# A change to a kernel

A Trainium2 kernel in raw Bass. Each change is traced through the code before it is run; then its result is given, and at the end why.

## The inputs

From the reference program:

~~~python
kernel_name = 'mk_lm_tower_d1_tok_ids768_r4_1a2ed3'
~~~

The reference program's inputs, by name, type and shape:

~~~text
x: int32 [16, 128]
mask_BS_i1_0: int32 [16, 128]
L0_tok_tok_table: float32 [8000, 192]
L0_tok_pos_table: float32 [128, 192]
L0_tok_type_table: float32 [2, 192]
L0_tok_gamma: float32 [192]
L0_tok_beta: float32 [192]
L0_attn_Wq: float32 [192, 192]
L0_attn_Wk: float32 [192, 192]
L0_attn_Wv: float32 [192, 192]
L0_attn_Wo: float32 [192, 192]
L0_ffn_phi: float32 [192, 64, 1]
L0_ffn_scale: float32 [1]
L0_ffn_w1: float32 [64, 192, 768]
L0_ffn_b1: float32 [64, 768]
L0_ffn_w2: float32 [64, 768, 192]
L0_ffn_b2: float32 [64, 192]
~~~

## The kernel

This version passes the check below. Parts that the changes do not touch are left out, as marked.

~~~python
from contextlib import ExitStack
import concourse.bass as bass
from concourse import mybir
F32 = mybir.dt.float32
I32 = mybir.dt.int32
U32 = mybir.dt.uint32
ACT = mybir.ActivationFunctionType
ALU = mybir.AluOpType
AX = mybir.AxisListType
P = 128
B, S = 16, 128
D = 192
HD = D // 2
H, FD = 12, 16
HH = H // 2
NE, F = 64, 768
NC, J = 8, 2
NPAIR = NE // 2
G = 8
NG = NE // G
GP = G // 2
KT1 = 2 * D // P
KT2 = F // P
SLOTS = 2 * GP
W1C = KT1 * F
W2C = 2 * KT2 * D
SLOT = W1C + W2C
LATE = 7620
TABLES = (8000, 128, 2)
MAGIC = float(0x5F3759DF)
PROJECT = ["XT'", "QK0'", "QK1'"]
ORDER = ["S0", "S1", "V", "PV0", "XN~", "YT0", "LT~", "PV1", "YN0", "XT'", "LN~", "WO0", "YT1", "QK0'", "DT~",
         "YN1", "XS~", "WO1", "QK1'", "CT~"]
def shared_uses(order):
    turns = [s for s in order if s[-1] in "'~V"]
    return {s: (n % 2, n // 2) for n, s in enumerate(turns)}, ((len(turns) + 1) // 2, len(turns) // 2)
def tower_kernel(nc, x, types, tok_table, pos_table, type_table, gamma, beta, wq, wk, wv, wo, phi, scale,
                 w1, b1, w2, b2, out):
    with ExitStack() as ctx:
        def sb(name, cols, parts=P):
            return ctx.enter_context(nc.sbuf_tensor(name, [parts, cols], F32))
        def sem(name):
            return ctx.enter_context(nc.semaphore(name))
        ring = sb("ring", SLOTS * SLOT)
        hidden = sb("hidden", B * D)[:, :].rearrange("p (b d) -> p b d", b=B)
# ... lines 46 to 50 left out
        late = sb("late", LATE)
        def carve(tensor, at, sizes):
            views = []
            for n in sizes:
                views.append(tensor[:, at:at + n])
                at += n
            return views, at
        (slot_out, h_sb, h_t, act_t, staged0, staged1, y_sb0, y_sb1), end = carve(
            late, 0, [B * D, F, F, F, KT1 * GP * 32, KT1 * GP * 32, D, D])
# ... lines 60 to 66 left out
        def w1_slot(k):
            return ring[:, k * SLOT:k * SLOT + W1C].rearrange("p (k f) -> p k f", k=KT1)
        def w2_slot(k):
            return ring[:, k * SLOT + W1C:(k + 1) * SLOT].rearrange("p (e t d) -> p e t d", e=2, t=KT2)
        EARLY_SLOT = 6
        (probs, q_diag, xa_t, q_t, k_t, xn_t, yn_t), end = carve(
            ring, EARLY_SLOT * SLOT + W1C, [2 * H * S, H * S, 2 * J * S, 2 * J * S, 2 * J * S, 2 * J * S, 2 * S])
        assert end <= SLOTS * SLOT, end
        (ids, phi_sq, phi_w, b1_sb), _ = carve(probs, 0, [6 * S, 2 * NE, 4 * NE, F])
        (emb, emb_sum, xa, v_aug, xn, yn, pv_sb, exp_d, log_t, disp, disp_t, log_c, exp_c, comb, w_qkv, w_o, mask,
         head_mask, phi_sb, phi_n, gam, bet, small, ones), end = carve(
            late, 0, [3 * J * D, J * D, J * D, J * H * 32, J * D, D, 3 * S, P, P, P, P, J * NE, J * NE, 2 * J * NE,
                      2 * 3 * D, 2 * D, S, HH, 2 * NE, 2 * NE, D, D, 166, HD])
        assert end <= LATE, end
        emb = emb.rearrange("p (t j d) -> p t j d", t=3, j=J)
        emb_sum = emb_sum.rearrange("p (j d) -> p j d", j=J)
        xa = xa.rearrange("p (j d) -> p j d", j=J)
        xa_t = xa_t.rearrange("p (c m) -> p c m", c=2)
# ... lines 85 to 88 left out
        probs = probs.rearrange("p (u h m) -> p u h m", u=2, h=H)
        xn = xn.rearrange("p (j d) -> p j d", j=J)
# ... lines 91 to 99 left out
        phi_sb, phi_sq = (a.rearrange("p (c n) -> p c n", c=2) for a in (phi_sb, phi_sq))
        psum = ctx.enter_context(nc.psum_tensor("psum", [P, 8, 512], F32))
        PV_BANK, Y_BANK, WO_BANK, SHARED_BANK = 3, 4, 5, 6
# ... lines 103 to 112 left out
        ids_ready = sem("ids_ready")
        ids_staged = sem("ids_staged")
        gathered = sem("gathered")
        emb_summed = sem("emb_summed")
        emb_normed = sem("emb_normed")
        scaled = sem("scaled")
        hidden_ready = sem("hidden_ready")
        xa_ready = sem("xa_ready")
# ... lines 121 to 128 left out
        diag_low = sem("diag_low")
        diag_high = sem("diag_high")
        scores_done = sem("scores_done")
        squared = sem("squared")
        masked = sem("masked")
        pv_done = sem("pv_done")
        pv_copied = sem("pv_copied")
        y_turned = sem("y_turned")
# ... lines 137 to 141 left out
        xn_ready = sem("xn_ready")
# ... lines 143 to 167 left out
        y_dram = nc.dram_tensor("slot_outputs", [NE * B, D], F32, kind="Internal").ap()
        def order_of(c):
            return PROJECT if c is None else [s for s in ORDER if runs(s, c)]
        def shared(stage, c):
            uses, _ = shared_uses(order_of(c))
            bank, before = uses[stage]
            if c is None or type(c) is int and c in (0, NC):
                bodies = {None: [], 0: [None], NC: [None, 0] + [1] * (NC - 2) + [NC - 1]}[c]
                return bank, before + sum(shared_uses(order_of(k))[1][bank] for k in bodies)
            start = sum(shared_uses(order_of(k))[1][bank] for k in (None, 0))
            each = shared_uses(order_of(1))[1][bank]
            return bank, c * each + (start - each + before)
        def runs_self(c):
            return type(c) is not int or c < NC
        def runs_next(c):
            return type(c) is not int or c < NC - 1
        def runs_embed(c):
            return type(c) is not int or c < NC - 2
        def runs_prev(c):
            return type(c) is not int or c > 0
        def couples(eng, body, peeled=2):
            body(0)
            with eng.Fori(1, NC - peeled) as c:
                body(c)
            for k in range(NC - peeled, NC - 1):
                body(k)
            body(NC - 1)
            body(NC)
        def runs(stage, c):
            if "'" in stage:
                return runs_next(c)
            return runs_prev(c) if "~" in stage else runs_self(c)
        def wait_free(eng, stage, c):
            bank, before = shared(stage, c)
            eng.wait_ge(shared_free[bank], before + 1)
        def diagonal(eng, c, j, g, ready):
            b = c * J + j
            if j == 0:
                eng.wait_ge(qk_copied, 2 * c + 1)
            if not first(b):
                eng.wait_ge(scores_done, 4 * b - 2 + 2 * g)
            eng.tensor_tensor(
                q_diag[0:HD, g], q_t[0:HD, g, j * S:(j + 1) * S].unsqueeze(1).to_broadcast([HD, HH, S]),
                head_mask[0:HD, :].unsqueeze(2).to_broadcast([HD, HH, S]), ALU.mult).then_inc(ready, 1)
        def first(i):
            return type(i) is int and i == 0
        def groups(eng, group):
            group(0, 0)
            group(0, 1)
            with eng.Fori(1, NG // 2) as i:
                group(i, 0)
                group(i, 1)
        def apart(eng):
            eng.sem_inc(waits_apart, 1)
        def turn(pe, to, of, rows):
            return pe.transpose(to, of, ident[0:rows, 0:rows])
        block = ctx.enter_context(nc.Block())
        @block.sync
        def _(sp):
            raw = ids.bitcast(I32)
            sp.dma_start(raw[0:B, 0:S], x).then_inc(ids_loaded, 16)
            sp.dma_start(raw[0:B, S:2 * S], types).then_inc(ids_loaded, 16)
            sp.dma_start(gam, gamma.rearrange("(o d) -> o d", o=1).to_broadcast([P, D])).then_inc(norm_loaded, 16)
            sp.dma_start(bet, beta.rearrange("(o d) -> o d", o=1).to_broadcast([P, D])).then_inc(norm_loaded, 16)
            sp.dma_start(phi_sb[0:HD], phi.rearrange("(c p) n o -> p c (n o)", c=2)).then_inc(phi_loaded, 16)
            sp.dma_start(phi_w[0:HD, 3 * NE:3 * NE + 1],
                         scale.rearrange("(o d) -> o d", o=1).to_broadcast([HD, 1])).then_inc(phi_loaded, 16)
            sp.dma_start(b1_sb[0:NE, :], b1).then_inc(b1_loaded, 16)
            for n, w in enumerate((wq, wk, wv)):
                sp.dma_start(w_qkv[0:HD, :, n * D:(n + 1) * D],
                             w.rearrange("(c p) n -> p c n", c=2)).then_inc(wqkv_loaded, 16)
            sp.dma_start(w_o, wo.rearrange("(c p) n -> p c n", c=2)).then_inc(wo_loaded, 16)
            w1_pairs = w1.rearrange("(n e) k f -> n (e k) f", e=2).rearrange("n (k p) f -> n p k f", p=P)
            w2_pairs = w2.rearrange("(n e) (p t) d -> n p e t d", e=2, t=KT2)
            def load_w1(slot, pair):
                sp.dma_start(w1_slot(slot), pair).then_inc(w1_loaded[slot], 16)
            def load_w2(slot, pair):
                sp.dma_start(w2_slot(slot), pair).then_inc(w2_loaded[slot], 16)
            for slot in range(EARLY_SLOT + 1):
                sp.wait_ge(gathered, 16 * 3 * J * min(slot + 3, NC))
                load_w1(slot, w1_pairs[slot])
                if slot < EARLY_SLOT:
                    load_w2(slot, w2_pairs[slot])
            wait_free(sp, "CT~", NC)
            load_w1(SLOTS - 1, w1_pairs[SLOTS - 1])
            for slot in range(EARLY_SLOT, SLOTS):
                load_w2(slot, w2_pairs[slot])
            sp.dma_start(slot_out[NE:P], b2.unsqueeze(1).to_broadcast([NE, B, D])).then_inc(b2_loaded, 16)
            with sp.Fori(1, NG // 2) as i:
                for u in range(2):
                    sp.wait_ge(w1_used, 2 * i + (u - 1))
                    for slot in range(GP * u, GP * (u + 1)):
                        load_w1(slot, w1_pairs[bass.ds(i * SLOTS + slot, 1)].squeeze(0))
                    sp.wait_ge(w2_used, 2 * i + (u - 1))
                    for slot in range(GP * u, GP * (u + 1)):
                        load_w2(slot, w2_pairs[bass.ds(i * SLOTS + slot, 1)].squeeze(0))
            for i in range(2):
                sp.wait_ge(y_stored[i], 16 * (NG // 2))
            sp.dma_start(slot_out[0:NE], y_dram.rearrange("(n b) d -> n b d", b=B)).then_inc(y_loaded, 16)
            for c in range(NC):
                sp.wait_ge(added, J * (c + 1))
                sp.dma_start(out[J * c:J * (c + 1)].rearrange("b m d -> m b d"),
                             hidden[:, J * c:J * (c + 1), :]).then_inc(out_stored, 16)
            sp.wait_ge(out_stored, 16 * NC)
        @block.gpsimd
        def _(pool):
            pool.memset(ident, 0.0).then_inc(zeroed, 1)
            pool.memset(mask, 1.0).then_inc(zeroed, 1)
            pool.memset(head_mask[0:HD, :], 1.0).then_inc(zeroed, 1)
            pool.memset(ones[0:HD, :], 1.0).then_inc(consts_ready, 1)
# ... lines 278 to 282 left out
            pool.affine_select(out=head_mask[0:HD, :], in_=head_mask[0:HD, :], compare_op=ALU.is_ge, fill=0.0,
                               base=0, pattern=[[-FD, HH]], channel_multiplier=1).then_inc(zeroed, 1)
            pool.wait_ge(zeroed, 4)
            pool.affine_select(out=head_mask[0:HD, :], in_=head_mask[0:HD, :], compare_op=ALU.is_ge, fill=0.0,
                               base=FD - 1, pattern=[[FD, HH]], channel_multiplier=-1).then_inc(consts_ready, 1)
            pool.iota(odd, pattern=[[0, 1]], base=0, channel_multiplier=1).then_inc(consts_ready, 1)
            pool.memset(v_aug[:, :, :, FD:32], 1.0).then_inc(consts_ready, 1)
            pool.memset(slots_t, 0.0).then_inc(consts_ready, 1)
            pool.wait_ge(norm_loaded, 32)
            pool.wait_ge(ids_ready, 1)
            id_all = small[:, 0:3 * B].bitcast(U32).rearrange("p (t b) -> p t b", t=3)
            id_couple = small[:, 48:48 + 3 * J].bitcast(U32).rearrange("p (t j) -> p t j", t=3)
            def gather(k):
                if not first(k):
                    pool.wait_ge(emb_summed, k)
                pool.tensor_copy(id_couple, id_all[:, :, bass.ds(k * J, J)]).then_inc(ids_staged, 1)
                pool.wait_ge(ids_staged, k + 1)
                apart(pool)
                for t, table in enumerate((tok_table, pos_table, type_table)):
                    for j in range(J):
                        pool.indirect_dma_start(
                            out=emb[:, t, j, :], out_offset=None, in_=table,
                            in_offset=bass.IndirectOffsetOnAxis(ap=id_couple[:, t, j:j + 1], axis=0),
                        ).then_inc(gathered, 16)
            def scale_shift(k):
                part = hidden[:, bass.ds(k * J, J), :]
                pool.wait_ge(emb_normed, k + 1)
                pool.tensor_tensor(part, part, gam.unsqueeze(1).to_broadcast([P, J, D]), ALU.mult)\
                    .then_inc(scaled, 1)
                pool.wait_ge(scaled, k + 1)
                apart(pool)
                pool.tensor_tensor(part, part, bet.unsqueeze(1).to_broadcast([P, J, D]), ALU.add)\
                    .then_inc(hidden_ready, 1)
            def body(c):
                if not runs_self(c):
                    return
                diagonal(pool, c, 1, 1, diag_high)
                if type(c) is not int or c < NC - 3:
                    gather(c + 3)
                if runs_embed(c):
                    scale_shift(c + 2)
                if runs_next(c):
                    diagonal(pool, c + 1, 0, 1, diag_high)
# ... lines 326 to 331 left out
            couples(pool, body, peeled=3)
            wait_free(pool, "XS~", NC)
            wait_free(pool, "CT~", NC)
            def stage(i, u):
                if not first(i):
                    pool.wait_ge(w1_used, 2 * i + (u - 1))
                pool.tensor_copy(staged[u], slots_t[:, :, bass.ds(i * SLOTS + GP * u, GP), :])\
                    .then_inc(slots_staged, 1)
            groups(pool, stage)
        @block.tensor
        def _(pe):
# ... lines 343 to 367 left out
            def scores(c, j):
                b = c * J + j
                if j == 0:
                    pe.wait_ge(qk_copied, 2 * (c + 1))
                for m, (bank, g, h0, n) in enumerate([(0, 0, 0, 4), (1, 0, 4, 2), (1, 1, 0, 2), (2, 1, 2, 4)]):
                    pe.wait_ge((diag_low, diag_high)[g], b + 1)
                    if not first(b) and m != 2:
                        pe.wait_ge(squared, 3 * b + (bank - 2))
                    at = {0: 0, 1: 0, 2: 2 * S, 3: 0}[m]
                    pe.matmul(psum[:, bank, at:at + n * S], k_t[0:HD, g, j * S:(j + 1) * S],
                              q_diag[0:HD, g, h0:h0 + n, :], start=True, stop=True,
                              skip_group_check=True).then_inc(scores_done, 1)
# ... lines 380 to 392 left out
            def turn_y(c, j):
                b = c * J + j
                pe.wait_ge(pv_copied, b + 1)
                if not first(b):
                    pe.wait_ge(yn_copied, b)
                for k in range(3):
                    mm = turn(pe, psum[:, Y_BANK, k * S:(k + 1) * S], pv_sb[:, k * S:(k + 1) * S], P)
                mm.then_inc(y_turned, 1)
            def turn_yn(c, j):
                pe.wait_ge(y_normed, c * J + (j + 1))
                for k in range(2):
                    mm = turn(pe, psum[0:HD, Y_BANK, k * S:(k + 1) * S], yn[:, k * HD:(k + 1) * HD], P)
                mm.then_inc(yn_turned, 1)
            def project_out(c, j):
                b = c * J + j
                pe.wait_ge(yn_copied, b + 1)
                if not first(b):
                    pe.wait_ge(attended, b)
                for k in range(2):
                    mm = pe.matmul(psum[:, WO_BANK, 0:D], yn_t[0:HD, k, :], w_o[:, k, :],
                                   start=(k == 0), stop=(k == 1))
                mm.then_inc(wo_done, 1)
# ... lines 415 to 452 left out
            def body(c):
                for stage in ORDER:
                    if not runs(stage, c):
                        continue
                    if "'" in stage or stage == "V":
                        project(stage, c)
                    elif "~" in stage:
                        route(stage, c)
                    else:
                        attend[stage[:-1]](c, int(stage[-1]))
# ... lines 463 to 482 left out
            def group(i, u):
                g = 2 * i + u
                pe.wait_ge(slots_staged, g + 1)
                for k in range(GP):
                    pe.wait_ge(w1_loaded[GP * u + k], 16 * (i + 1))
                for kt in range(KT1):
                    for half in range(2):
                        for k in range(GP):
                            mm = pe.matmul(psum[32 * k:32 * k + 32, half, 0:F // 2], staged[u][:, kt, k, :],
                                           w1_slot(GP * u + k)[:, kt, half * (F // 2):(half + 1) * (F // 2)],
                                           start=(kt == 0), stop=(kt == KT1 - 1), skip_group_check=True)
                mm.then_inc(w1_used, 1)
                pe.wait_ge(h_copied, 2 * g + 2)
                for t in range(KT2):
                    mm = turn(pe, psum[:, 2 + t // 4, (t % 4) * P:(t % 4 + 1) * P], h_sb[:, t, :], P)
                    if t in (3, KT2 - 1):
                        mm.then_inc(h_turned, 1)
                for k in range(GP):
                    pe.wait_ge(w2_loaded[GP * u + k], 16 * (i + 1))
                if u or not first(i):
                    pe.wait_ge(y_ready, g)
                for t in range(KT2):
                    if t in (0, 4):
                        pe.wait_ge(act_ready, 2 * g + (1 if t == 0 else 2))
                    for k in range(GP):
                        mm = pe.matmul(psum[32 * k:32 * k + 32, 4, 0:2 * D], act_t[:, t, 32 * k:32 * k + 32],
                                       w2_slot(GP * u + k)[:, :, t, :], start=(t == 0), stop=(t == KT2 - 1),
                                       skip_group_check=True)
                mm.then_inc(w2_used, 1)
# ... lines 512 to 518 left out
                          start=True, stop=True).then_inc(combined, 1)
        @block.vector
        def _(dve):
            BEFORE, BODY = 94, 32
            base, done = [0], [0]
            def tick(ins):
                done[0] += 1
                ins.then_inc(vec_step, 1)
            def settle():
                dve.wait_ge(vec_step, base[0] + done[0])
            def step(ins):
                tick(ins)
                settle()
            def rsqrt(y, v, t):
                step(dve.tensor_scalar(y.bitcast(I32), v.bitcast(I32), 1, None, ALU.logical_shift_right))
                step(dve.tensor_scalar(y.bitcast(I32), y.bitcast(I32), -1.0, MAGIC, ALU.mult, ALU.add))
                for _ in range(3):
                    step(dve.scalar_tensor_tensor(out=t, in0=v, scalar=-0.5, in1=y, op0=ALU.mult, op1=ALU.mult))
                    step(dve.tensor_tensor(t, t, y, ALU.mult))
                    step(dve.scalar_tensor_tensor(out=y, in0=t, scalar=1.5, in1=y, op0=ALU.add, op1=ALU.mult))
            EMB, ATT, ROU = 0, J, 2 * J
            stats = small[:, 60:96].rearrange("p (j s) -> p j s", s=6)
# ... lines 541 to 545 left out
            def statistics(e, a, r):
                def bn(at, rows):
                    for j in range(J):
                        ins = dve.bn_stats(stats[:, at + j, :], rows(j))
                    return ins
                def row(k):
                    return lambda j: hidden[:, bass.ds(k * J + j, 1), :]
                for k, done_rows in ((e, emb_normed), (a, xa_ready), (r, xn_ready)):
                    if k is not None and not first(k):
                        dve.wait_ge(done_rows, k)
                if e is not None:
                    dve.wait_ge(gathered, 16 * 3 * J * (e + 1))
                    tick(dve.tensor_tensor(emb_sum, emb[:, 0], emb[:, 1], ALU.add))
                if a is not None:
                    dve.wait_ge(hidden_ready, a + 1)
                    apart(dve)
                    ins = bn(ATT, row(a))
                if e is not None:
                    settle()
                    dve.tensor_tensor(emb_sum, emb_sum, emb[:, 2], ALU.add).then_inc(emb_summed, 1)
                if r is not None:
                    dve.wait_ge(attended, J * (r + 1))
                    apart(dve)
                    ins = bn(ROU, row(r))
                if e is not None:
                    dve.wait_ge(emb_summed, e + 1)
                    apart(dve)
                    ins = bn(EMB, lambda j: emb_sum[:, j, :])
                step(ins)
                apart(dve)
                for at, k in ((ATT, a), (ROU, r), (EMB, e)):
                    if k is not None:
                        for j in range(J):
                            ins = dve.bn_aggr(mv[:, at + j, :], stats[:, at + j, :])
                step(ins)
                if e is not None:
                    tick(dve.tensor_scalar(vs[:, EMB:EMB + J], mv[:, EMB:EMB + J, 1], 1e-12, None, ALU.add))
                if a is not None:
                    tick(dve.tensor_scalar(vs[:, ATT:ATT + J], mv[:, ATT:ATT + J, 1], 1e-5, None, ALU.add))
                if r is not None:
                    tick(dve.tensor_scalar(vs[:, ROU:ROU + J], mv[:, ROU:ROU + J, 1], 1e-5, None, ALU.add))
                    tick(dve.tensor_scalar(vs[:, ROU + J:], mv[:, ROU:ROU + J, 1], float(D), None, ALU.mult))
                settle()
            def normalise(e, a, r, here=None):
                def rows(k, out, source, at, scale_by, ready):
                    if k is None:
                        return
                    for j in range(J):
                        ins = dve.tensor_scalar(out(j), source(j), mv[:, at + j, 0:1], scale_by(j),
                                                ALU.subtract, ALU.mult)
                    ins.then_inc(ready, 1)
                rsqrt(rs, vs, tmp)
                if here is not None:
                    diagonal(dve, here, 1, 0, diag_low)
                length, rstd_r, inverse = tmp[:, 0:J], rs[:, ROU:ROU + J], tmp[:, J:2 * J]
                if r is not None:
                    tick(dve.tensor_tensor(length, vs[:, ROU + J:], rs[:, ROU + J:], ALU.mult))
                    settle()
                    step(dve.tensor_tensor(length, length, rstd_r, ALU.mult))
                    step(dve.tensor_scalar(length, length, 1e-12, None, ALU.max))
                    tick(dve.reciprocal(inverse, length))
                    settle()
                    step(dve.tensor_tensor(rstd_r, rstd_r, inverse, ALU.mult))
                rows(r, lambda j: xn[:, j:j + 1, :], lambda j: hidden[:, bass.ds(r * J + j, 1), :], ROU,
                     lambda j: rs[:, ROU + j:ROU + j + 1], xn_ready)
                if here is not None:
                    mask_scores(here, 0)
                rows(a, lambda j: xa[:, j:j + 1, :], lambda j: hidden[:, bass.ds(a * J + j, 1), :], ATT,
                     lambda j: rs[:, ATT + j:ATT + j + 1], xa_ready)
                rows(e, lambda j: hidden[:, bass.ds(e * J + j, 1), :], lambda j: emb_sum[:, j:j + 1, :], EMB,
                     lambda j: rs[:, EMB + j:EMB + j + 1], emb_normed)
            def mask_scores(c, j):
                b = c * J + j
                for k in range(3):
                    part = probs[:, j, 4 * k:4 * k + 4, :]
                    dve.wait_ge(squared, 3 * b + (k + 1))
                    dve.scalar_tensor_tensor(out=part, in0=part, scalar=1.0,
                                             in1=mask.unsqueeze(1).to_broadcast([P, 4, S]),
                                             op0=ALU.add, op1=ALU.mult).then_inc(masked, 1)
            def normalise_y(c, j):
                dve.wait_ge(y_turned, c * J + (j + 1))
                heads = psum[:, Y_BANK, 0:3 * S].rearrange("p (h e) -> p h e", e=32)
                step(dve.tensor_scalar(den_y, heads[:, :, FD], 2e-12, None, ALU.add))
                step(dve.reciprocal(rec_y, den_y))
                dve.tensor_tensor(yn.rearrange("p (h e) -> p h e", e=FD), heads[:, :, 0:FD],
                                  rec_y.unsqueeze(2).to_broadcast([P, H, FD]), ALU.mult).then_inc(y_normed, 1)
            def add_attention(c, j):
                b = c * J + j
                dve.wait_ge(wo_done, b + 1)
                row = hidden[:, bass.ds(b, 1), :]
                dve.tensor_tensor(row, row, psum[:, WO_BANK, 0:D].unsqueeze(1), ALU.add).then_inc(attended, 1)
            def dispatch_max(c):
                bank, before = shared("LT~", c)
                dve.wait_ge(shared_full[bank], before + 1)
                dve.tensor_reduce(max_d, psum[:, SHARED_BANK + bank, 0:S], AX.X, ALU.max, negate=True)\
                    .then_inc(max_d_ready, 1)
            def dispatch_norm(c):
                dve.wait_ge(exp_d_ready, c)
                step(dve.reciprocal(rec_d, den_d))
                dve.tensor_scalar(disp, exp_d, rec_d, None, ALU.mult).then_inc(disp_ready, 1)
            def combine_max(c):
                bank, before = shared("LN~", c)
                dve.wait_ge(shared_full[bank], before + 1)
                logits = psum[:, SHARED_BANK + bank, 0:P].rearrange("p (j n) -> p j n", j=J)
                step(dve.tensor_reduce(max_c, logits, AX.X, ALU.max))
                step(dve.tensor_tensor(log_c, logits, max_c.unsqueeze(2).to_broadcast([P, J, NE]), ALU.subtract))
                dve.sem_inc(shared_free[bank], 1)
                dve.sem_inc(log_c_ready, 1)
            def combine_norm(c):
                dve.wait_ge(exp_c_ready, c)
                step(dve.tensor_reduce(den_c, exp_c, AX.X, ALU.add))
                step(dve.reciprocal(rec_c, den_c))
                dve.tensor_tensor(comb, exp_c.unsqueeze(2).to_broadcast([P, J, 2, NE]),
                                  rec_c.unsqueeze(2).unsqueeze(3).to_broadcast([P, J, 2, NE]), ALU.mult)\
                    .then_inc(comb_ready, 1)
            def body(c):
# ... lines 662 to 666 left out
                if not runs_embed(c):
                    dve.wait_ge(emb_normed, NC)
                if not runs_next(c):
                    dve.wait_ge(xa_ready, NC)
                statistics(*those)
                normalise(*those, c if here else None)
                if here:
                    mask_scores(c, 1)
                if prev:
                    dispatch_max(c)
                if here:
# ... lines 678 to 680 left out
                    combine_max(c)
                if here:
                    add_attention(c, 0)
                    normalise_y(c, 1)
                if runs_next(c):
                    diagonal(dve, c + 1, 0, 0, diag_low)
                if prev:
# ... lines 688 to 690 left out
                if type(c) is not int:
                    assert done[0] == BODY, done[0]
                    base[0], done[0] = BEFORE + (NC - 3) * BODY, 0
            dve.memset(vs, 1.0).then_inc(vec_step, 1)
            done[0] += 1
            dve.wait_ge(ids_loaded, 32)
# ... lines 697 to 706 left out
            dve.wait_ge(ids_turned, 1)
            dve.tensor_copy(small[:, 0:3 * B].bitcast(U32), psum[:, Y_BANK, 0:3 * B]).then_inc(ids_ready, 1)
            dve.wait_ge(consts_ready, 7)
            step(dve.tensor_scalar(odd, odd, 4, 1, ALU.logical_shift_right, ALU.bitwise_and))
            dve.wait_ge(phi_loaded, 32)
            dve.tensor_tensor(phi_sq[0:HD], phi_sb[0:HD], phi_sb[0:HD], ALU.mult).then_inc(phi_squared, 1)
            dve.wait_ge(phi_summed, 1)
            n2, r, t = (phi_w[0:HD, i * NE:(i + 1) * NE] for i in range(3))
# ... lines 715 to 722 left out
            dve.wait_ge(b1_turned, 1)
            dve.tensor_copy(b1_t, psum[:, PV_BANK, 0:KT2 * NE].rearrange("p (t n) -> p t n", t=KT2))\
                .then_inc(b1_ready, 1)
            for k in range(2):
                statistics(k, None, None)
                normalise(k, None, None)
                if k == 0:
                    statistics(None, 0, None)
                    normalise(None, 0, None)
                    dve.wait_ge(xa_ready, 1)
            diagonal(dve, 0, 0, 0, diag_low)
            couples(dve, body)
            def group(i, u):
                g = 2 * i + u
                dve.wait_ge(w1_used, g + 1)
                dve.tensor_copy(h_sb[:, :, P // 2:P].rearrange("p t c -> p c t"),
                                psum[:, 1, 0:F // 2].rearrange("p (c t) -> p c t", t=KT2)).then_inc(h_copied, 1)
                for part, (t0, t1) in enumerate(((0, 4), (4, KT2))):
                    dve.wait_ge(h_turned, 2 * g + (part + 1))
                    dve.tensor_tensor(
                        h_t[:, t0:t1], psum[:, 2 + part, 0:(t1 - t0) * P].rearrange("p (t e b) -> p t e b", e=G, b=B),
                        b1_t[:, t0:t1, bass.ds(g * G, G)].unsqueeze(3).to_broadcast([P, t1 - t0, G, B]),
                        ALU.add).then_inc(bias_added, 1)
                dve.wait_ge(y_low, g + 1)
                apart(dve)
                dve.copy_predicated(y_sb[u], odd.to_broadcast([P, D]), psum[:, 4, D:2 * D]).then_inc(y_ready, 1)
            dve.wait_ge(slots_staged, 1)
            groups(dve, group)
# ... lines 751 to 755 left out
        def _(act):
            def evacuate(stage, c):
                if c is not None and not runs(stage, c):
                    return
                bank, before = shared(stage, c)
                full = psum[:, SHARED_BANK + bank, :]
                act.wait_ge(shared_full[bank], before + 1)
                if stage == "XT'":
                    ins = act.copy(xa_t[0:HD], full[0:HD, :].rearrange("p (h m) -> p h m", h=2))
                elif stage[:2] == "QK":
                    n = int(stage[2])
                    act.copy((q_t, k_t)[n][0:HD], full[0:HD, :].rearrange("p (h m) -> p h m", h=2))\
                        .then_inc(qk_copied, 1)
                    act.wait_ge(qk_copied, n + 1 if c is None else 2 * (c + 1) + (n + 1))
                    act.sem_inc(shared_free[bank], 1)
                    return
                elif stage == "V":
                    ins = act.copy(v_aug[:, :, :, 0:FD], full[:, 0:J * D].rearrange("p (j h e) -> p j h e", j=J, e=FD))
                elif stage == "XN~":
                    ins = act.copy(xn_t[0:HD], full[0:HD, :].rearrange("p (h m) -> p h m", h=2))
                elif stage == "DT~":
                    ins = act.copy(disp_t, full[:, 0:P].rearrange("p (j n) -> p j n", j=J))
                elif stage == "XS~":
                    part = full[:, 0:3 * J * NPAIR].rearrange("p (t j n) -> p t n j", t=3, j=J)
                    even, oddn = bass.ds(c * J - J, J), bass.ds(c * J + (B - J), J)
                    act.copy(slots_t[:, 0, :, even], part[:, 0])
                    act.copy(slots_t[:, 2, :, oddn], part[:, 1])
                    act.copy(slots_t[0:NE, 1, :, even], part[0:NE, 2])
                    ins = act.copy(slots_t[NE:P, 1, :, oddn], part[NE:P, 2])
                else:
                    ins = act.copy(combine_t[:, bass.ds(c * J - J, J), :],
                                   full[:, 0:J * S].rearrange("p (j m) -> p j m", j=J))
                ins.then_inc(shared_free[bank], 1)
            def square(c, j):
                b = c * J + j
                for k, ready in enumerate((1, 3, 4)):
                    act.wait_ge(scores_done, 4 * b + ready)
                    act.activation(probs[:, j, 4 * k:4 * k + 4, :],
                                   psum[:, k, :].rearrange("p (h m) -> p h m", h=4), ACT.Square,
                                   bias=1.0, scale=0.25).then_inc(squared, 1)
            def copy_pv(c, j):
                act.wait_ge(pv_done, c * J + (j + 1))
                act.copy(pv_sb, psum[:, PV_BANK, 0:3 * S]).then_inc(pv_copied, 1)
            def copy_yn(c, j):
                act.wait_ge(yn_turned, c * J + (j + 1))
                act.copy(yn_t[0:HD], psum[0:HD, Y_BANK, 0:2 * S].rearrange("p (c m) -> p c m", c=2))\
                    .then_inc(yn_copied, 1)
            def dispatch_exp(c):
                if not runs_prev(c):
                    return
                bank, before = shared("LT~", c)
                logits = psum[:, SHARED_BANK + bank, 0:S]
                act.wait_ge(max_d_ready, c)
                act.activation(exp_d, logits, ACT.Exp, bias=max_d, accum_out=den_d).then_inc(exp_d_ready, 1)
                act.copy(log_t, logits).then_inc(shared_free[bank], 1)
            def combine_exp(c):
                if runs_prev(c):
                    act.wait_ge(log_c_ready, c)
                    act.activation(exp_c, log_c, ACT.Exp).then_inc(exp_c_ready, 1)
            def body(c):
                here = runs_self(c)
                if here:
                    square(c, 0)
                    square(c, 1)
                    evacuate("V", c)
                    copy_pv(c, 0)
                evacuate("XN~", c)
                dispatch_exp(c)
# ... lines 824 to 827 left out
                combine_exp(c)
                evacuate("QK0'", c)
                evacuate("DT~", c)
                if here:
                    copy_yn(c, 1)
                evacuate("XS~", c)
                evacuate("QK1'", c)
                evacuate("CT~", c)
            max_d, den_d = small[:, 132:133], small[:, 133:134]
            act.wait_ge(consts_ready, 7)
# ... lines 838 to 840 left out
            def group(i, u):
                g = 2 * i + u
                act.wait_ge(w1_used, g + 1)
                act.copy(h_sb[:, :, 0:P // 2].rearrange("p t c -> p c t"),
                         psum[:, 0, 0:F // 2].rearrange("p (c t) -> p c t", t=KT2)).then_inc(h_copied, 1)
                for part, (t0, t1) in enumerate(((0, 4), (4, KT2))):
                    act.wait_ge(bias_added, 2 * g + (part + 1))
                    act.activation(act_t[:, t0:t1, :], h_t[:, t0:t1].rearrange("p t e b -> p t (e b)"), ACT.Gelu)\
                        .then_inc(act_ready, 1)
                act.wait_ge(w2_used, g + 1)
                if not first(i):
                    act.wait_ge(y_stored[u], 16 * i)
                act.copy(y_sb[u], psum[:, 4, 0:D]).then_inc(y_low, 1)
                act.wait_ge(y_ready, g + 1)
                act.dma_start(y_dram[bass.ds(g * P, P), :], y_sb[u]).then_inc(y_stored[u], 16)
            groups(act, group)
_INS = ['x', 'mask_BS_i1_0', 'L0_tok_tok_table', 'L0_tok_pos_table', 'L0_tok_type_table', 'L0_tok_gamma',
        'L0_tok_beta', 'L0_attn_Wq', 'L0_attn_Wk', 'L0_attn_Wv', 'L0_attn_Wo', 'L0_ffn_phi', 'L0_ffn_scale',
        'L0_ffn_w1', 'L0_ffn_b1', 'L0_ffn_w2', 'L0_ffn_b2']
_OUT = ((16, 128, 192), 'float32')
def kernel(**inputs):
# ... lines 862 to 867 left out
    for name in _INS:
        a = _np.ascontiguousarray(inputs[name])
        arrays[f"in_{name}_dram"] = a
        args.append(nc.dram_tensor(f"in_{name}_dram", a.shape, _mybir.dt.from_np(a.dtype), kind="ExternalInput").ap())
    shape, dtype = _OUT
    args.append(nc.dram_tensor("out_0_dram", shape, _mybir.dt.from_np(_np.dtype(dtype)), kind="ExternalOutput").ap())
# ... lines 874 to 877 left out
~~~

## The check

Each version is built for the chip and then run in the instruction-level simulator with its race detector on. The run must end, and the outputs must be finite and agree with the reference within bounds. A version can fail by a data race, a semaphore race, a deadlock, NaN or inf, wrong values, a read of memory that it has not written, or a refusal by the build. The simulator fills memory that was never written with NaN and refuses most reads of bytes that still belong to an earlier tile.

## Change 1, to the kernel above

~~~diff
--- before.py
+++ after.py
@@ -29,8 +29,8 @@
 TABLES = (8000, 128, 2)
 MAGIC = float(0x5F3759DF)
 PROJECT = ["XT'", "QK0'", "QK1'"]
-ORDER = ["S0", "S1", "V", "PV0", "XN~", "YT0", "LT~", "PV1", "YN0", "XT'", "LN~", "WO0", "YT1", "QK0'", "DT~",
-         "YN1", "XS~", "WO1", "QK1'", "CT~"]
+ORDER = ["S0", "V", "S1", "PV0", "YT0", "XN~", "LT~", "PV1", "YN0", "XT'", "LN~", "WO0", "YT1", "QK0'", "DT~",
+         "QK1'", "YN1", "XS~", "WO1", "CT~"]
 def shared_uses(order):
     turns = [s for s in order if s[-1] in "'~V"]
     return {s: (n % 2, n // 2) for n, s in enumerate(turns)}, ((len(turns) + 1) // 2, len(turns) // 2)
@@ -72,13 +72,14 @@
         (probs, q_diag, xa_t, q_t, k_t, xn_t, yn_t), end = carve(
             ring, EARLY_SLOT * SLOT + W1C, [2 * H * S, H * S, 2 * J * S, 2 * J * S, 2 * J * S, 2 * J * S, 2 * S])
         assert end <= SLOTS * SLOT, end
-        (ids, phi_sq, phi_w, b1_sb), _ = carve(probs, 0, [6 * S, 2 * NE, 4 * NE, F])
+        (ids, phi_sq, phi_w, b1_sb, emb_second), end = carve(probs, 0, [6 * S, 2 * NE, 4 * NE, F, 3 * J * D])
+        assert end <= 2 * H * S
         (emb, emb_sum, xa, v_aug, xn, yn, pv_sb, exp_d, log_t, disp, disp_t, log_c, exp_c, comb, w_qkv, w_o, mask,
          head_mask, phi_sb, phi_n, gam, bet, small, ones), end = carve(
             late, 0, [3 * J * D, J * D, J * D, J * H * 32, J * D, D, 3 * S, P, P, P, P, J * NE, J * NE, 2 * J * NE,
                       2 * 3 * D, 2 * D, S, HH, 2 * NE, 2 * NE, D, D, 166, HD])
         assert end <= LATE, end
-        emb = emb.rearrange("p (t j d) -> p t j d", t=3, j=J)
+        emb, emb_second = (a.rearrange("p (t j d) -> p t j d", t=3, j=J) for a in (emb, emb_second))
         emb_sum = emb_sum.rearrange("p (j d) -> p j d", j=J)
         xa = xa.rearrange("p (j d) -> p j d", j=J)
         xa_t = xa_t.rearrange("p (c m) -> p c m", c=2)
@@ -113,6 +114,7 @@
         ids_ready = sem("ids_ready")
         ids_staged = sem("ids_staged")
         gathered = sem("gathered")
+        gathered_second = sem("gathered_second")
         emb_summed = sem("emb_summed")
         emb_normed = sem("emb_normed")
         scaled = sem("scaled")
@@ -244,14 +246,16 @@
             def load_w2(slot, pair):
                 sp.dma_start(w2_slot(slot), pair).then_inc(w2_loaded[slot], 16)
             for slot in range(EARLY_SLOT + 1):
-                sp.wait_ge(gathered, 16 * 3 * J * min(slot + 3, NC))
+                sp.wait_ge(gathered, 16 * 3 * J * min(slot + 2, NC - 1))
                 load_w1(slot, w1_pairs[slot])
                 if slot < EARLY_SLOT:
                     load_w2(slot, w2_pairs[slot])
+            sp.wait_ge(pv_done, B)
+            load_w1(SLOTS - 1, w1_pairs[SLOTS - 1])
+            load_w2(EARLY_SLOT, w2_pairs[EARLY_SLOT])
+            wait_free(sp, "LT~", NC)
+            load_w2(SLOTS - 1, w2_pairs[SLOTS - 1])
             wait_free(sp, "CT~", NC)
-            load_w1(SLOTS - 1, w1_pairs[SLOTS - 1])
-            for slot in range(EARLY_SLOT, SLOTS):
-                load_w2(slot, w2_pairs[slot])
             sp.dma_start(slot_out[NE:P], b2.unsqueeze(1).to_broadcast([NE, B, D])).then_inc(b2_loaded, 16)
             with sp.Fori(1, NG // 2) as i:
                 for u in range(2):
@@ -293,17 +297,22 @@
             id_all = small[:, 0:3 * B].bitcast(U32).rearrange("p (t b) -> p t b", t=3)
             id_couple = small[:, 48:48 + 3 * J].bitcast(U32).rearrange("p (t j) -> p t j", t=3)
             def gather(k):
-                if not first(k):
-                    pool.wait_ge(emb_summed, k)
-                pool.tensor_copy(id_couple, id_all[:, :, bass.ds(k * J, J)]).then_inc(ids_staged, 1)
-                pool.wait_ge(ids_staged, k + 1)
+                rows, landed = (emb_second, gathered_second) if type(k) is int and k == 1 else (emb, gathered)
+                if type(k) is not int or k > 1:
+                    pool.wait_ge(emb_summed, 1 if type(k) is int and k == 2 else k)
+                if type(k) is int:
+                    index = id_all[:, :, k * J:(k + 1) * J]
+                else:
+                    index = id_couple
+                    pool.tensor_copy(id_couple, id_all[:, :, bass.ds(k * J, J)]).then_inc(ids_staged, 1)
+                    pool.wait_ge(ids_staged, k - 3)
                 apart(pool)
                 for t, table in enumerate((tok_table, pos_table, type_table)):
                     for j in range(J):
                         pool.indirect_dma_start(
-                            out=emb[:, t, j, :], out_offset=None, in_=table,
-                            in_offset=bass.IndirectOffsetOnAxis(ap=id_couple[:, t, j:j + 1], axis=0),
-                        ).then_inc(gathered, 16)
+                            out=rows[:, t, j, :], out_offset=None, in_=table,
+                            in_offset=bass.IndirectOffsetOnAxis(ap=index[:, t, j:j + 1], axis=0),
+                        ).then_inc(landed, 16)
             def scale_shift(k):
                 part = hidden[:, bass.ds(k * J, J), :]
                 pool.wait_ge(emb_normed, k + 1)
@@ -519,7 +528,7 @@
                           start=True, stop=True).then_inc(combined, 1)
         @block.vector
         def _(dve):
-            BEFORE, BODY = 94, 32
+            BEFORE, BODY = 81, 32
             base, done = [0], [0]
             def tick(ins):
                 done[0] += 1
@@ -529,12 +538,18 @@
             def step(ins):
                 tick(ins)
                 settle()
-            def rsqrt(y, v, t):
-                step(dve.tensor_scalar(y.bitcast(I32), v.bitcast(I32), 1, None, ALU.logical_shift_right))
+            def rsqrt(y, v, t, batch=None):
+                tick(dve.tensor_scalar(y.bitcast(I32), v.bitcast(I32), 1, None, ALU.logical_shift_right))
+                if batch is not None:
+                    diagonal(dve, batch[0], batch[1] + 1, 0, diag_low)
+                settle()
                 step(dve.tensor_scalar(y.bitcast(I32), y.bitcast(I32), -1.0, MAGIC, ALU.mult, ALU.add))
-                for _ in range(3):
+                for k in range(3):
                     step(dve.scalar_tensor_tensor(out=t, in0=v, scalar=-0.5, in1=y, op0=ALU.mult, op1=ALU.mult))
-                    step(dve.tensor_tensor(t, t, y, ALU.mult))
+                    tick(dve.tensor_tensor(t, t, y, ALU.mult))
+                    if batch is not None:
+                        mask_scores(batch[0], batch[1], k)
+                    settle()
                     step(dve.scalar_tensor_tensor(out=y, in0=t, scalar=1.5, in1=y, op0=ALU.add, op1=ALU.mult))
             EMB, ATT, ROU = 0, J, 2 * J
             stats = small[:, 60:96].rearrange("p (j s) -> p j s", s=6)
@@ -554,15 +569,20 @@
                     if k is not None and not first(k):
                         dve.wait_ge(done_rows, k)
                 if e is not None:
-                    dve.wait_ge(gathered, 16 * 3 * J * (e + 1))
-                    tick(dve.tensor_tensor(emb_sum, emb[:, 0], emb[:, 1], ALU.add))
+                    if type(e) is int and e == 1:
+                        rows3 = emb_second
+                        dve.wait_ge(gathered_second, 16 * 3 * J)
+                    else:
+                        rows3 = emb
+                        dve.wait_ge(gathered, 16 * 3 * J * (1 if first(e) else e))
+                    tick(dve.tensor_tensor(emb_sum, rows3[:, 0], rows3[:, 1], ALU.add))
                 if a is not None:
                     dve.wait_ge(hidden_ready, a + 1)
                     apart(dve)
                     ins = bn(ATT, row(a))
                 if e is not None:
                     settle()
-                    dve.tensor_tensor(emb_sum, emb_sum, emb[:, 2], ALU.add).then_inc(emb_summed, 1)
+                    dve.tensor_tensor(emb_sum, emb_sum, rows3[:, 2], ALU.add).then_inc(emb_summed, 1)
                 if r is not None:
                     dve.wait_ge(attended, J * (r + 1))
                     apart(dve)
@@ -587,46 +607,54 @@
                     tick(dve.tensor_scalar(vs[:, ROU + J:], mv[:, ROU:ROU + J, 1], float(D), None, ALU.mult))
                 settle()
             def normalise(e, a, r, here=None):
-                def rows(k, out, source, at, scale_by, ready):
-                    if k is None:
-                        return
-                    for j in range(J):
-                        ins = dve.tensor_scalar(out(j), source(j), mv[:, at + j, 0:1], scale_by(j),
-                                                ALU.subtract, ALU.mult)
-                    ins.then_inc(ready, 1)
-                rsqrt(rs, vs, tmp)
-                if here is not None:
-                    diagonal(dve, here, 1, 0, diag_low)
+                def centre(k, out, source, at, j):
+                    return dve.tensor_scalar(out, source, mv[:, at + j, 0:1], rs[:, at + j:at + j + 1],
+                                             ALU.subtract, ALU.mult)
+                def attention_row(j):
+                    if a is not None:
+                        ins = centre(a, xa[:, j:j + 1, :], hidden[:, bass.ds(a * J + j, 1), :], ATT, j)
+                        if j == J - 1:
+                            ins.then_inc(xa_ready, 1)
+                def embedded_row(j):
+                    if e is not None:
+                        ins = centre(e, hidden[:, bass.ds(e * J + j, 1), :], emb_sum[:, j:j + 1, :], EMB, j)
+                        if j == J - 1:
+                            ins.then_inc(emb_normed, 1)
+                rsqrt(rs, vs, tmp, None if here is None else (here, 0))
+                if r is None:
+                    for row in (attention_row, embedded_row):
+                        for j in range(J):
+                            row(j)
+                    return
                 length, rstd_r, inverse = tmp[:, 0:J], rs[:, ROU:ROU + J], tmp[:, J:2 * J]
-                if r is not None:
-                    tick(dve.tensor_tensor(length, vs[:, ROU + J:], rs[:, ROU + J:], ALU.mult))
-                    settle()
-                    step(dve.tensor_tensor(length, length, rstd_r, ALU.mult))
-                    step(dve.tensor_scalar(length, length, 1e-12, None, ALU.max))
-                    tick(dve.reciprocal(inverse, length))
-                    settle()
-                    step(dve.tensor_tensor(rstd_r, rstd_r, inverse, ALU.mult))
-                rows(r, lambda j: xn[:, j:j + 1, :], lambda j: hidden[:, bass.ds(r * J + j, 1), :], ROU,
-                     lambda j: rs[:, ROU + j:ROU + j + 1], xn_ready)
-                if here is not None:
-                    mask_scores(here, 0)
-                rows(a, lambda j: xa[:, j:j + 1, :], lambda j: hidden[:, bass.ds(a * J + j, 1), :], ATT,
-                     lambda j: rs[:, ATT + j:ATT + j + 1], xa_ready)
-                rows(e, lambda j: hidden[:, bass.ds(e * J + j, 1), :], lambda j: emb_sum[:, j:j + 1, :], EMB,
-                     lambda j: rs[:, EMB + j:EMB + j + 1], emb_normed)
-            def mask_scores(c, j):
-                b = c * J + j
-                for k in range(3):
-                    part = probs[:, j, 4 * k:4 * k + 4, :]
-                    dve.wait_ge(squared, 3 * b + (k + 1))
-                    dve.scalar_tensor_tensor(out=part, in0=part, scalar=1.0,
-                                             in1=mask.unsqueeze(1).to_broadcast([P, 4, S]),
-                                             op0=ALU.add, op1=ALU.mult).then_inc(masked, 1)
+                tick(dve.tensor_tensor(length, vs[:, ROU + J:], rs[:, ROU + J:], ALU.mult))
+                attention_row(0)
+                settle()
+                tick(dve.tensor_tensor(length, length, rstd_r, ALU.mult))
+                attention_row(1)
+                settle()
+                tick(dve.tensor_scalar(length, length, 1e-12, None, ALU.max))
+                embedded_row(0)
+                settle()
+                tick(dve.reciprocal(inverse, length))
+                embedded_row(1)
+                settle()
+                step(dve.tensor_tensor(rstd_r, rstd_r, inverse, ALU.mult))
+                for j in range(J):
+                    ins = centre(r, xn[:, j:j + 1, :], hidden[:, bass.ds(r * J + j, 1), :], ROU, j)
+                ins.then_inc(xn_ready, 1)
+            def mask_scores(c, j, k):
+                part = probs[:, j, 4 * k:4 * k + 4, :]
+                dve.wait_ge(squared, 3 * (c * J + j) + (k + 1))
+                dve.scalar_tensor_tensor(out=part, in0=part, scalar=1.0, in1=mask.unsqueeze(1).to_broadcast([P, 4, S]),
+                                         op0=ALU.add, op1=ALU.mult).then_inc(masked, 1)
+            heads = psum[:, Y_BANK, 0:3 * S].rearrange("p (h e) -> p h e", e=32)
+            def invert_y(c, j):
+                dve.wait_ge(y_turned, c * J + (j + 1))
+                step(dve.tensor_scalar(den_y, heads[:, :, FD], 2e-12, None, ALU.add))
+                tick(dve.reciprocal(rec_y, den_y))
             def normalise_y(c, j):
-                dve.wait_ge(y_turned, c * J + (j + 1))
-                heads = psum[:, Y_BANK, 0:3 * S].rearrange("p (h e) -> p h e", e=32)
-                step(dve.tensor_scalar(den_y, heads[:, :, FD], 2e-12, None, ALU.add))
-                step(dve.reciprocal(rec_y, den_y))
+                settle()
                 dve.tensor_tensor(yn.rearrange("p (h e) -> p h e", e=FD), heads[:, :, 0:FD],
                                   rec_y.unsqueeze(2).to_broadcast([P, H, FD]), ALU.mult).then_inc(y_normed, 1)
             def add_attention(c, j):
@@ -669,9 +697,13 @@
                 if not runs_next(c):
                     dve.wait_ge(xa_ready, NC)
                 statistics(*those)
+                if first(c):
+                    diagonal(dve, 0, 0, 0, diag_low)
                 normalise(*those, c if here else None)
                 if here:
-                    mask_scores(c, 1)
+                    for k in range(3):
+                        mask_scores(c, 1, k)
+                    invert_y(c, 0)
                 if prev:
                     dispatch_max(c)
                 if here:
@@ -681,6 +713,7 @@
                     combine_max(c)
                 if here:
                     add_attention(c, 0)
+                    invert_y(c, 1)
                     normalise_y(c, 1)
                 if runs_next(c):
                     diagonal(dve, c + 1, 0, 0, diag_low)
@@ -723,14 +756,10 @@
             dve.wait_ge(b1_turned, 1)
             dve.tensor_copy(b1_t, psum[:, PV_BANK, 0:KT2 * NE].rearrange("p (t n) -> p t n", t=KT2))\
                 .then_inc(b1_ready, 1)
-            for k in range(2):
-                statistics(k, None, None)
-                normalise(k, None, None)
-                if k == 0:
-                    statistics(None, 0, None)
-                    normalise(None, 0, None)
-                    dve.wait_ge(xa_ready, 1)
-            diagonal(dve, 0, 0, 0, diag_low)
+            statistics(0, None, None)
+            normalise(0, None, None)
+            statistics(1, 0, None)
+            normalise(1, 0, None)
             couples(dve, body)
             def group(i, u):
                 g = 2 * i + u
@@ -816,8 +845,10 @@
                 here = runs_self(c)
                 if here:
                     square(c, 0)
+                    evacuate("V", c)
+                    if first(c):
+                        act.wait_ge(emb_summed, 2)
                     square(c, 1)
-                    evacuate("V", c)
                     copy_pv(c, 0)
                 evacuate("XN~", c)
                 dispatch_exp(c)
@@ -828,10 +859,10 @@
                 combine_exp(c)
                 evacuate("QK0'", c)
                 evacuate("DT~", c)
+                evacuate("QK1'", c)
                 if here:
                     copy_yn(c, 1)
                 evacuate("XS~", c)
-                evacuate("QK1'", c)
                 evacuate("CT~", c)
             max_d, den_d = small[:, 132:133], small[:, 133:134]
             act.wait_ge(consts_ready, 7)
~~~

### Trace

1. Hunks in order.
 - ORDER: V before S1, YT0 before XN~, QK1' before YN1 and XS~. Touches shared banks 6 and 7.
 - `emb_second` carved from `probs`, with an assert; new semaphore `gathered_second`.
 - sync: `gathered` thresholds lowered; slots 6 and 7 loaded earlier, after `pv_done` and LT~ waits.
 - gpsimd: gather(1) goes to `emb_second`; whole-number k reads ids straight from `id_all`; `ids_staged` count becomes k - 3.
 - vector: BEFORE is 81; `rsqrt` interleaves a diagonal and masks; statistics picks its buffer; normalise is reordered; `normalise_y` is split; the first diagonal moves into body(0); the prologue merges.
 - scalar: V is evacuated before square(c,1), with an `emb_summed` wait at c=0; QK1' is evacuated earlier.

2. Space. The offsets inside `probs` are ids 0..768, phi_sq to 896, phi_w to 1152, b1_sb to 1920, emb_second to 1920+1152=3072. The bound 2*12*128 is 3072, so the assert holds exactly. `end` is reassigned again before its next assert.

3. Does `emb_second` collide with scores? probs[:,1] covers 1536..3072, so only square(0,1) touches it. ACT runs `act.wait_ge(emb_summed, 2)` before it. The second increment comes from the e=1 add of `rows3[:, 2]`, after the first add was settled. Both reads are finished, and the gather's writes were awaited by `gathered_second` at 96. The vector engine needs no j=1 square to reach that add, so the wait cannot block.

4. Gather counts. k=0 brings `gathered` to 96, k=1 goes to the other semaphore, k=2 gives 192, k gives 96k, k=7 gives 672. Vector waits are 96 for e=0, 192 for e=2 and 96e later. Sync waits 96*min(slot+2,7), from 192 to 672, all reachable. Can increments mix? gather(2) waits `emb_summed` 1, which follows 96; gather(3) waits 3, which follows 192. On `gathered`, each batch is full before the next starts.

5. Index memory. gather(3) in body(0) is a whole number and uses `id_all`, written before `ids_ready`. The pool loop, peeled=3, runs c=1..4, so k=4..7 and waits 1..4 on `ids_staged`; one increment per trip matches. Bodies 5 to 7 gather nothing. Overwriting `id_couple` follows `emb_summed >= k`, so the previous batch has landed. gather(2) overwrites `emb` only after sum 0.

6. Early weights. W1C=W2C=2304, SLOT=4608. The scratch starts at 29952. Slot 6 w2 covers probs 0..2304; slot 7 w1 covers probs 2304..3072 plus all 1536 of q_diag; slot 7 w2 covers xa_t, q_t, k_t, xn_t, yn_t (512*4+256=2304), ending at 36864. `pv_done` 16 follows the last PV on the PE, which follows every score matmul; squares and masks feed it. That frees the first two regions.

7. Could slot 7 w2 overwrite `xn_t` before LN~ reads it? Route is left out. `log_t` is written by `act.copy(log_t, logits)` just before LT~'s bank is freed, and no printed line reads it, while LN~ yields logits with tokens on partitions. That fits LN~ transposing `log_t`, making LT~ the last reader of `xn_t`. The other four tensors are last read in body 7, before LT~ of body 8: `xa_t`, `k_t` and `yn_t` on the in-order PE, `q_t` by the `diagonal` calls whose `diag_low` and `diag_high` S1 waits for. The LN~ operand remains unseen, a residual doubt.

8. Shared banks. A full middle body now gives V0 XN1 LT0 XT1 LN0 QK0' 1 DT0 QK1' 1 XS0 CT1. `shared` derives counts from ORDER, and the totals stay 5 and 5. Printed ACT evacuation order V, XN, LT, ..., QK0', DT, QK1', XS, CT agrees. Bodies 7 and 8 keep their relative order. LN's free comes from the vector engine; project and route, which hold the PE-side waits, are left out.

9. Tick counts. The old prologue took 15+14+15=44 here. The new one takes 15 for (0) and 5+11=16 for (1,0), so 31. The difference 13 gives 94-13=81. A middle body is 7 in statistics, 11 in rsqrt, 5 for the length, 4 for two `invert_y`, 1+2+2 for the router, giving 32.

10. Hang through rsqrt at c=0? The first diagonal waits `qk_copied` 1, fed by prologue projection after `xa_ready` 1 from normalise(1,0). statistics(2,1) before it needs `gathered` 192 and `hidden_ready` 2; both rest on sums and norms already issued. diagonal(0,1) waits `scores_done` 2, the two low-group matmuls of S0. Masks wait `squared` 1..3, which need only S0 and the pool's high diagonal. At c=3 the pool supplies that diagonal at the end of its body 2, after `emb_normed` 5, already given by vector body 2.

11. `invert_y(c,0)` waits `y_turned` 2c+1 before `dispatch_max`. The PE reaches YT0 after S0, V, S1, PV0. S1 needs diagonals already issued, PV0 needs the masks, YT0 needs copy_pv after square(c,1). None needs a later vector instruction. In ORDER, YT0 now precedes XN~, so no router stage blocks it. invert_y(c,1) rewrites `rec_y` only after YT1, which waits for `yn_copied` of image 0 and hence its normalisation.

12. Overwrites. `xa` is rewritten after masks of S0(c), and XT' of body c-1 precedes S0 on the PE. `xn` is rewritten after `attended`, whose WO1 still follows XS~ in ORDER, including body 8. `q_t` and `k_t` at QK1' follow S1. `v_aug` at V follows PV1 of the previous body. The previous K and Q users are all older on the PE.

13. normalise interleaving. attention_row and embedded_row read `rs` columns 0..3, settled in rsqrt; the length chain writes `tmp` and columns 4..5. No bytes cross. xn is computed after the final step. The last row of each kind signals completion, and the next statistics waits on those counts before rewriting `mv` and `emb_sum`. At c=6, with e None, only attention rows run, and the body's `emb_normed` wait covers reuse. The split `normalise_y` settles the ticked reciprocal before reading `rec_y`.

14. Operands. The new DMA offsets are [P,1] slices of SBUF ids of the same dtype as before; no new PSUM operand appears, and gpsimd touches none.

15. Weighing. Every traced count and overwrite closes. The riskiest new access is the slot 7 w2 load over `xn_t`, closed by `wait_free(sp, "LT~", NC)` as long as LN~ works from `log_t`. The other sharp one, `emb_second` under square(0,1), is closed by `act.wait_ge(emb_summed, 2)`. The forecast is a pass.

Verdict before the run: it passes the check (chance of passing: 84 in 100).

### Result

The version passed the check.

## Why change 1 passed

A near version failed with a semaphore race:

~~~text
SemaphoreRace: DVE (I-1436) waits for semaphore $112 gathered >= 96, which can be met by Pool (I-211) (incremented it to 16), Pool (I-214) (incremented it to 32), Pool (I-217) (incremented it to 48), Pool (I-220) (incremented it to 64), Pool (I-223) (incremented it to 80), Pool (I-226) (incremented it to 96) and also by Pool (I-230) (incremented it to 112), Pool (I-233) (incremented it to 128), Pool (I-236) (incremented it to 144), Pool (I-239) (incremented it to 160), Pool (I-242) (incremented it to 176), Pool (I-245) (incremented it to 192): on hardware the wait may pass after either.
~~~

From that version to this one:

~~~diff
--- before.py
+++ after.py
@@ -115,4 +115,5 @@
         ids_staged = sem("ids_staged")
         gathered = sem("gathered")
+        gathered_second = sem("gathered_second")
         emb_summed = sem("emb_summed")
         emb_normed = sem("emb_normed")
@@ -246,5 +247,5 @@
                 sp.dma_start(w2_slot(slot), pair).then_inc(w2_loaded[slot], 16)
             for slot in range(EARLY_SLOT + 1):
-                sp.wait_ge(gathered, 16 * 3 * J * min(slot + 3, NC))
+                sp.wait_ge(gathered, 16 * 3 * J * min(slot + 2, NC - 1))
                 load_w1(slot, w1_pairs[slot])
                 if slot < EARLY_SLOT:
@@ -297,5 +298,5 @@
             id_couple = small[:, 48:48 + 3 * J].bitcast(U32).rearrange("p (t j) -> p t j", t=3)
             def gather(k):
-                rows = emb_second if type(k) is int and k == 1 else emb
+                rows, landed = (emb_second, gathered_second) if type(k) is int and k == 1 else (emb, gathered)
                 if type(k) is not int or k > 1:
                     pool.wait_ge(emb_summed, 1 if type(k) is int and k == 2 else k)
@@ -312,5 +313,5 @@
                             out=rows[:, t, j, :], out_offset=None, in_=table,
                             in_offset=bass.IndirectOffsetOnAxis(ap=index[:, t, j:j + 1], axis=0),
-                        ).then_inc(gathered, 16)
+                        ).then_inc(landed, 16)
             def scale_shift(k):
                 part = hidden[:, bass.ds(k * J, J), :]
@@ -569,6 +570,10 @@
                         dve.wait_ge(done_rows, k)
                 if e is not None:
-                    dve.wait_ge(gathered, 16 * 3 * J * (e + 1))
-                    rows3 = emb_second if type(e) is int and e == 1 else emb
+                    if type(e) is int and e == 1:
+                        rows3 = emb_second
+                        dve.wait_ge(gathered_second, 16 * 3 * J)
+                    else:
+                        rows3 = emb
+                        dve.wait_ge(gathered, 16 * 3 * J * (1 if first(e) else e))
                     tick(dve.tensor_tensor(emb_sum, rows3[:, 0], rows3[:, 1], ALU.add))
                 if a is not None:
~~~

The change issues `gather(1)` with no wait on `emb_summed`, so two batches of six row gathers are in flight together. `emb_second` gives the second batch its own bytes, but bytes alone are not enough. In the near version both batches incremented `gathered`. Its message shows the vector wait `gathered >= 96` reachable by the first six increments (16 to 96) and also by the next six (112 to 192), so the wait could pass before the first batch had landed.

The passing version sends batch 1 to `gathered_second` through `landed` and waits `dve.wait_ge(gathered_second, 16 * 3 * J)`. On `gathered`, batch 2 is issued only after `emb_summed` reaches 1, which follows the wait for 96. Batch 3 needs `emb_summed` 3, which follows 192. The thresholds 96, 192 and 96e, and the sync engine's `min(slot + 2, NC - 1)`, leave out the batch that moved.

Before the change, `if not first(k): pool.wait_ge(emb_summed, k)` kept batches apart. The deciding rule is in the message, and the Trainium skill's DMA page agrees: two DMAs in flight on one semaphore can fill each other's count, so each in-flight slot needs its own if any wait counts one slot alone.

On a chip. No chip run of this version is shown, and a pass in the simulator leaves that open.

The trace in hindsight. Step 4 decided it: it asked "Can increments mix?" and closed it with the `emb_summed` waits and the second semaphore.

Three phrases are false, none deciding. Step 3: "only square(0,1) touches it"; `mask_scores(0, 1, k)` also rewrites `probs[:, 1]` in place, after `squared`. Step 13: "only attention rows run"; at c=6 the two `centre(r, ...)` rows for `xn` run too. Step 12: "The previous K and Q users are all older on the PE"; `q_t` is copied at QK0', not QK1', and its readers are the `diagonal` calls on the vector engine and gpsimd. They are ordered before QK0' because S1 waits for `diag_low` and `diag_high` and precedes QK0' on the PE.

Recounted and right: 3072, 29952, 36864, 44 against 31 ticks, 81, 32, and five turns per shared bank.

Step 7 guessed that LN~ reads `log_t`, and step 8 left the waits in route and project open. The pass settles, for the checker, that the slot 7 load and the new stage order are ordered.

To carry over. When a change lets a second batch of DMAs start before the first is awaited, check that it has its own buffer, and its own semaphore if any wait counts the first batch alone, and recount every threshold on the old semaphore, including those on other engines.
